# A change to a kernel

A Trainium2 kernel in raw Bass. Each change is traced through the code before it is run; then its result is given, and at the end why.

## The inputs

The reference program's inputs, by name, type and shape:

~~~text
L0_attn_X: float32 [32, 256, 128]
L0_attn_W_q: float32 [256, 128]
L0_attn_W_k: float32 [256, 128]
L0_attn_W_v: float32 [256, 128]
L0_attn_W_o: float32 [128, 256]
L0_attn_lambda_q1: float32 [16, 8]
L0_attn_lambda_k1: float32 [16, 8]
L0_attn_lambda_q2: float32 [16, 8]
L0_attn_lambda_k2: float32 [16, 8]
L0_attn_rms_scale: float32 [16]
L0_ffn_router_w: float32 [8, 128]
L0_ffn_router_b: float32 [8]
L0_ffn_gate_w: float32 [8, 512, 128]
L0_ffn_up_w: float32 [8, 512, 128]
L0_ffn_down_w: float32 [8, 128, 512]
L0_c: float32 [32, 128]
L0_wmod: float32 [128, 768]
~~~

## The kernel

This version passes the check below. Parts that the changes do not touch are left out, as marked.

~~~python
import concourse.bass as bass
from concourse import mybir
from contextlib import ExitStack
import itertools
import numpy as np
F32 = mybir.dt.float32
F32R = mybir.dt.float32r
BF16 = mybir.dt.bfloat16
I32 = mybir.dt.int32
U32 = mybir.dt.uint32
ALU = mybir.AluOpType
ACT = mybir.ActivationFunctionType
AX = mybir.AxisListType
P = 128
NB, SEQ, DIM = 32, 256, 128
NH, DH = 16, 8
NT = SEQ // P
NE, FF = 8, 512
FCH = FF // P
TILES = NB * NT
HU = NH // 2
EPS = 1e-5
# ... lines 23 to 26 left out
LANE = 64
# ... lines 28 to 30 left out
SHIFTS = 2
SHIFT_AT = QK_ROWS + EDGES
ALL_ROWS = SHIFT_AT + SHIFTS
NM_COLS = NT * 2 * SHIFTS * (NH // 2)
Q_SLOTS = (0, 0, 0, 1, 1, 2)
K_RUNS = ((0, 3), (3, 2), (5, 1))
VW = 32
# ... lines 38 to 46 left out
BANK = 512
PAIRS = NH // 2
NBANKS = 3 * PAIRS
SETUP_SILU, SETUP_LAM, SETUP_ROWS, SETUP_DONE = 3, 5, 16, 22
ROUTE_TOP, ROUTE_BOTH, ROUTE_CARRY, ROUTE_ROWS, ROUTE_STEPS = 3, 8, 12, 16, 16
# ... lines 52 to 58 left out
        self.half = c // 2 if pair is None else pair + c // 2
    def plus(self, d):
        return Batch(self.pair_reg, self.c + d)
class Event:
    def __init__(self, sem, per=1):
        self.sem, self.per = sem, per
    def at(self, b, k=None):
        return b.n * self.per + (self.per if k is None else k)
def wait(eng, event, b, k=None):
    if b.static and (b.c < 0 or event.at(b, k) <= 0):
        return
    assert b.c * event.per + (event.per if k is None else k) > 0
    eng.wait_ge(event.sem, event.at(b, k))
def wait_half(eng, event, b):
# ... lines 73 to 75 left out
    eng.wait_ge(event.sem, (b.half + 1) * event.per)
def adaln_block(nc, x, w_qk, w_v, w_o, lambdas, rms_col, router_w, router_b, gate_w, up_w, down_w,
                c_t, w_mod, max_ones, ident, mask_q, before, iota, ramp, pair_no, tile_no, filler, out):
    ctx = ExitStack()
    with ctx:
        def sb(name, shape, dt=F32):
            return ctx.enter_context(nc.sbuf_tensor(name, shape, dt))
# ... lines 83 to 86 left out
        def ev(name, per=1):
            return Event(sem(name), per)
# ... lines 89 to 91 left out
        k_parts = dram("k_parts", [NB, 2, 3, DH, NH, SEQ], BF16)
        max_parts = dram("max_parts", [NB, 2, 2, SHIFTS, HU, SEQ], BF16)
        mod_rows = dram("mod_rows", [NB, 4 * DIM])
# ... lines 95 to 100 stand in the diff
        edge = sb("edge", [1, 2, EDGES, SEQ], BF16)
        beforeb = sb("beforeb", [P, P], BF16)
        onesb = sb("onesb", [P, P], BF16)
# ... lines 104 to 112 left out
        out_scale = sb("out_scale", [P, PAIRS])
# ... lines 114 to 124 left out
        probs = sb("probs", [P, 2, 6, BANK])
# ... lines 126 to 135 left out
        ot = sb("ot", [P, 2, 4, SEQ])
# ... lines 137 to 146 left out
        NV = NT * NH + 2 * NT
# ... lines 148 to 158 left out
        top8i = sb("top8i", [P, NT, 8], U32)
        topf = sb("topf", [P, 2, NT])
        chosen = sb("chosen", [P, 2 * NT, NE])
        both = sb("both", [P, NT, NE], BF16)
# ... lines 163 to 188 left out
        p_out = ps("p_out", [P, 2, SEQ])
# ... lines 190 to 212 left out
        NSAVE = SLOTS + 3
        parts_saved = ev("parts_saved", 16 * NSAVE)
# ... lines 215 to 218 left out
        max_ps = ev("max_ps", NBANKS)
        max_done = ev("max_done", NBANKS)
        nm_step = ev("nm_step", 2 * SHIFTS)
        nm_ps = ev("nm_ps", 2)
        nmt_ready = ev("nmt_ready", 2)
        nm_saved = ev("nm_saved", 2 * 16 * NT)
        nm_loaded = [ev(f"nm_loaded{w}", 32) for w in range(2)]
        exp_ps = ev("exp_ps", NBANKS)
# ... lines 227 to 233 stand in the diff
        o_ready = ev("o_ready")
        osq_ready = ev("osq_ready")
# ... lines 236 to 241 left out
        ont_ready = ev("ont_ready")
        wo_ps = ev("wo_ps")
        attn_scaled = ev("attn_scaled")
        x1_ready = ev("x1_ready")
        stats2 = ev("stats2", NT + NT)
# ... lines 247 to 250 left out
        h2t_ready = ev("h2t_ready")
        lg_ps = ev("lg_ps")
        route = ev("route", ROUTE_STEPS)
# ... lines 254 to 282 left out
        def iterations(eng, body, looped=True):
# ... lines 284 to 290 left out
            with eng.Fori(0, LOOPED // 2) as pair:
                body(Batch(pair, base))
                body(Batch(pair, base + 1))
            for i in range(base + LOOPED, NB + TAIL):
                body(Batch(None, i))
        def settle(eng):
# ... lines 297 to 309 stand in the diff
            for back in range(1, 4 * len(readers)):
                event, k, d = readers[(turn - back) % len(readers)]
                b = i.plus(d + (turn - back) // len(readers))
                if active(b):
                    wait(pe, event, b, k)
                    return
                if b.static and b.c < 0 and back > 3 * len(readers):
                    return
# ... lines 318 to 320 left out
        act_g, hid = (ot[:, j, :, :].rearrange("p (a g) k -> p a (g k)", a=2) for j in range(2))
# ... lines 322 to 357 left out
            def plus(self, d):
                return Tile(self.reg, self.c + d, self.ring)
# ... lines 360 to 381 left out
        def ffn_sp(sp):
# ... lines 383 to 394 left out
            sp.wait_ge(pv_done.sem, PAIRS * NB)
# ... lines 396 to 458 left out
        def ffn_activations(act):
            def body(j):
# ... lines 461 to 465 left out
                if t_active(jd):
# ... lines 467 to 469 left out
                    nc.scalar.activation(rows_out[:, jd.slot, :], p_down, ACT.Copy,
                                         scale=rows_in[:, jd.slot, DIM + 1:DIM + 2]).then_inc(rows_ready, 1)
# ... lines 472 to 479 left out
        def ffn_vector(dve):
            V = nc.vector
            count = [0]
            def step(ins):
                count[0] += 1
                ins.then_inc(tables, 1)
                dve.wait_ge(tables, count[0])
            dve.wait_ge(route.sem, ROUTE_STEPS * NB)
# ... lines 488 to 497 left out
            dve.wait_ge(pv_done.sem, PAIRS * NB)
# ... lines 499 to 509 left out
            def body(j):
# ... lines 511 to 517 left out
                if t_active(j):
# ... lines 519 to 521 left out
                    V.tensor_tensor(hid[:, j.c % 2, :], act_g[:, j.c % 2, :], p_up[:, j.c % 2, :], ALU.mult).then_inc(hid_ready, 1)
# ... lines 523 to 527 left out
            def final(g):
# ... lines 529 to 531 left out
                V.tensor_tensor(fin_out[:, g.slot, :], fin_in[:, g.slot, 0, :], fin_in[:, g.slot, 1, :], ALU.add).then_inc(fin_step, 1)
                dve.wait_ge(fin_step, 2 * g.n + 1)
                fo = fin_out[:, g.slot, :].rearrange("p (b t c) -> p b t c", b=GROUP, c=DIM)
                V.tensor_tensor(fo, fo, fin_gb[:, g.slot, :, :].unsqueeze(2).to_broadcast([P, GROUP, NT, DIM]), ALU.mult).then_inc(fin_step, 1)
            groups(dve, final)
        def ffn_pool(pool):
# ... lines 538 to 548 left out
            def final(g):
                pool.wait_ge(fin_step, 2 * g.n + 2)
                nc.gpsimd.tensor_tensor(fin_out[:, g.slot, :], fin_out[:, g.slot, :],
                                        xres[:, bass.ds(g.n * GROUP * SEQ, GROUP * SEQ)], ALU.add).then_inc(fin_done, 1)
            groups(pool, final)
        @block.sync
        def _(sp):
            for dst, src in ((ct[:], c_t), (w_mod_sb, w_mod)):
                sp.dma_start(dst, src).then_inc(cond_loaded, 16)
            for j in range(4):
                sp.dma_start(lamv[:, j, :], lambdas[j]).then_inc(consts_loaded, 16)
            for dst, src in ((idf[:], ident), (maskf, mask_q), (beforef, before), (iota8[:], iota),
# ... lines 561 to 563 left out
                sp.dma_start(dst, src).then_inc(consts_loaded, 16)
# ... lines 565 to 575 left out
            def body(i):
# ... lines 577 to 592 left out
                if active(b):
                    wait(sp, l_ready, b)
                    for s, part in enumerate(Q_SLOTS):
                        buf = (part_h, part_m, part_l)[part]
                        sp.dma_start(q_parts[bass.ds(b.n, 1), :, s, :, :, :].rearrange("a t d h k -> (a d h) t k"),
                                     buf[:, 0, :].rearrange("p (t k) -> p t k", t=2)
                                     ).then_inc(parts_saved.sem, 16)
                    for part, buf in enumerate((part_h, part_m, part_l)):
# ... lines 601 to 611 stand in the diff
                        sp.wait_ge(mods_saved, 16)
                    wait(sp, h2_step, b.plus(-2))
# ... lines 614 to 616 left out
            def load_unit(b, w):
                slot = 2 * b.par + w
                wait(sp, exp_ps, b.plus(-2), NBANKS // 2 * (w + 1))
                wait(sp, parts_saved, b)
                for t in range(2):
                    sp.dma_start(qt[LANE * t:LANE * t + QK_ROWS, slot, :, :],
                                 q_parts[bass.ds(b.n, 1), t, :, :, w * HU:(w + 1) * HU, :]
                                 .rearrange("a s d h k -> (a s d) h k")).then_inc(unit_loaded[w].sem, 16)
                    for s0, ns in K_RUNS:
                        r0 = LANE * t + s0 * DH
                        sp.dma_start(kt[r0:r0 + ns * DH, slot, :, :],
                                     k_parts[bass.ds(b.n, 1), t, 0:ns, :, w * HU:(w + 1) * HU, :]
                                     .rearrange("a s d h k -> (a s d) h k")).then_inc(unit_loaded[w].sem, 16)
            def move_max(b, w):
                wait(sp, nmt_ready, b, w + 1)
# ... lines 632 to 645 left out
        def _(pe):
# ... lines 647 to 656 left out
            def max_unit(b, n):
                if not active(b):
                    return
                t, k, bank, slot, heads = n % 2, n % 6, n % 2, 2 * b.par + n // (NBANKS // 2), unit_heads(n)
                rows = slice(LANE * t, LANE * t + SHIFT_AT)
                masks = slice(LANE * t, LANE * t + LANE)
                if n in (0, NBANKS // 2):
                    wait(pe, unit_loaded[n // (NBANKS // 2)], b)
                if n >= 2:
                    wait(pe, max_done, b, n - 1)
# ... lines 667 to 673 stand in the diff
                        yield nc.tensor.matmul(p_max[:, bank, j * P:(j + 1) * P], qt[rows, slot, h, 0:P],
# ... lines 675 to 681 stand in the diff
                        m.then_inc(max_ps.sem, 1)
                    yield m
            def exp_unit(b, n):
                if not active(b):
                    return
                t, k, bank, slot, heads = 1 - n % 2, n % 6, n % 3, 2 * b.par + n // (NBANKS // 2), unit_heads(n)
                rows = slice(LANE * t, LANE * t + ALL_ROWS)
                if n in (0, NBANKS // 2):
                    wait(pe, nm_loaded[n // (NBANKS // 2)], b)
                if n >= 3:
                    wait(pe, exp_done, b, n - 2)
# ... lines 693 to 699 stand in the diff
                        m = nc.tensor.matmul(p_exp[:, bank, j * P:(j + 1) * P], kt[rows, slot, h, P:SEQ],
                                             qt[rows, slot, h, P:SEQ], start=True, stop=True)
                    if j == len(heads) - 1:
# ... lines 703 to 706 left out
                    pass
            def outputs(b, g):
# ... lines 709 to 730 stand in the diff
            def project(i, b, j, turn):
                mix_free(pe, i, 0, turn)
# ... lines 733 to 736 left out
            def max_to_rows(i, b, w, turn):
                mix_free(pe, i, 1, turn)
                wait(pe, nm_step, b, SHIFTS * (w + 1))
                settle(pe)
                nc.tensor.transpose(p_mix[:, 1, 0:LANE].bitcast(BF16), nm[:, w, :], idb[:]).then_inc(nm_ps.sem, 1)
            def body(i):
                bA, bV, b1, b2, bC, bW, bR = (i.plus(d) for d in (2, 1, 1, 0, -1, -2, -3))
                for s in range(NH):
                    n = s + s // 2
# ... lines 746 to 752 stand in the diff
                        if g < 0 and active(bC):
                            outputs(bC, g + PAIRS)
                    if s == 0 and active(bA):
                        mix_free(pe, i, 0, 0)
                        wait(pe, xn_ready, bA)
# ... lines 758 to 765 stand in the diff
                                m = nc.tensor.transpose(
                                    p_mix[:, 1, (2 * half + tile) * P:(2 * half + tile + 1) * P],
                                    on_tok[:, tile, half * P:(half + 1) * P], idf[:])
                        m.then_inc(ont_ps.sem, 1)
# ... lines 770 to 777 stand in the diff
                                m = nc.tensor.matmul(p_mix[:, 1, tile * P:(tile + 1) * P],
# ... lines 779 to 794 stand in the diff
                        m.then_inc(h2t_ps.sem, 1)
                    if s == 7 and active(bR):
                        mix_free(pe, i, 1, 5)
                        wait(pe, h2t_ready, bR)
# ... lines 799 to 802 left out
                    if s == 8 and active(bV):
                        mix_free(pe, i, 0, 4)
# ... lines 805 to 809 left out
                    if s == 9 and active(b1):
                        max_to_rows(i, b1, 0, 6)
                    if s == 10 and active(bR):
                        mix_free(pe, i, 1, 7)
                        wait(pe, route, bR, ROUTE_BOTH)
                        nc.tensor.matmul(p_mix[:, 1, 0:2 * NE], beforeb[:], both[:].rearrange("p t e -> p (t e)"),
                                         start=True, stop=False)
                        nc.tensor.matmul(p_mix[:, 1, NE:2 * NE], onesb[:], both[:, 0, :], start=False, stop=True)
                        for tile in range(NT):
# ... lines 819 to 825 stand in the diff
            iterations(pe, body, looped=False)
            ffn_products(pe)
        @block.scalar
        def _(act):
            nc.scalar.preload_act_table_set("natural_log_exp_and_others")
            act.wait_ge(cond_loaded, 32)
            nc.scalar.activation(silu_t[:, 0, :], ct[:], ACT.Exp, scale=-1.0).then_inc(setup_a, 1)
            act.wait_ge(setup_v, SETUP_LAM)
            nc.scalar.activation(lams[:], lams[:], ACT.Exp).then_inc(setup_a, 1)
            for dst, src in ((wg, gate_w), (wu, up_w), (wd, down_w)):
# ... lines 836 to 849 stand in the diff
                if k == 0:
                    wait(act, pv_done, b, 2 * quad - 2) if quad >= 2 else wait(act, pv_done, b.plus(-1), PAIRS + 2 * quad - 2)
                nc.scalar.activation(probs[:, quad % 2, k, :], p_exp[:, n % 3, :], ACT.Exp, scale=SCALE).then_inc(exp_done.sem, 1)
            def copy_max(b, w):
                wait(act, nm_ps, b, w + 1)
                wait(act, nm_saved, b.plus(-1), 16 * (w + 1))
                nc.scalar.copy(nmt[:, w, :], p_mix[0:NM_COLS, 1, 0:LANE].bitcast(BF16)).then_inc(nmt_ready.sem, 1)
            def high_part(b, j):
                wait(act, proj_ps, b, j + 1)
                wait(act, parts_saved, b.plus(-1))
# ... lines 860 to 863 left out
            def body(i):
                bL, bA, bV, b1, b2, bC, bW, bR = (i.plus(d) for d in (3, 2, 1, 1, 0, -1, -2, -3))
                for s in range(NH):
                    if active(b2):
                        exp_bank(b2, s + s // 2)
                        if s % 2:
                            exp_bank(b2, s + s // 2 + 1)
                    if s == 0 and active(bA):
                        wait(act, xt_ps, bA)
                        wait(act, v_ps, bA.plus(-2))
# ... lines 874 to 902 stand in the diff
                        wait(act, v_ps, bV)
                        wait(act, pv_done, bV.plus(-2))
                        nc.scalar.copy(v[:, bV.par, :, :, 0:2 * DH].rearrange("p t h d -> p (t h) d"),
                                       p_mix[:, 0, :].rearrange("p (j d) -> p j d", d=2 * DH)).then_inc(v_ready.sem, 1)
                    if s == 9 and active(b1):
                        copy_max(b1, 0)
                    if s == 10 and active(bR):
                        wait(act, route, bR, ROUTE_TOP)
                        for tile in range(NT):
                            m = nc.scalar.activation(gexp[:, tile:tile + 1], top8[:, tile, 0:1], ACT.Exp,
                                                     scale=-1.0, bias=top8[:, tile, 1:2])
# ... lines 914 to 917 left out
                    if s == 13 and (active(bL) or active(bC) or active(bW)):
                        act.wait_ge(log_done, i.n + LEAD)
                        nc.scalar.activation(root[:], root[:], ACT.Exp, scale=-0.5).then_inc(root_ready, 1)
                    if s == 15 and (active(bL) or active(bW)):
                        act.wait_ge(newton, NEWTON * (i.n + LEAD))
                    if s == 15 and active(bL):
                        wait(act, xt_ps, bL.plus(-1))
                        settle(act)
                        for tile in range(NT):
                            c = NT * NH + tile
                            nc.scalar.activation(xn[:, tile, :], xres[:, bass.ds(bL.n * SEQ + tile * DIM, DIM)], ACT.Identity,
                                                 bias=neg_mr[:, tile:tile + 1], scale=rstd[:, c:c + 1]).then_inc(xn_ready.sem, 1)
                    if s == 15 and active(bW):
                        if not (bW.static and bW.c < 2):
                            wait_half(act, scattered[bW.par], bW.plus(-2))
                        wait(act, h2t_ps, bW.plus(-2))
                        wait(act, h2_copied, bW.plus(-2))
                        settle(act)
                        for tile in range(NT):
                            c = NT * NH + NT + tile
                            nc.scalar.activation(h2[:, bW.par, 0, tile, 0:DIM], xres[:, bass.ds(bW.n * SEQ + tile * DIM, DIM)],
                                                 ACT.Identity, bias=neg_mr[:, NT + tile:NT + tile + 1],
                                                 scale=rstd[:, c:c + 1]).then_inc(xn2_ready.sem, 1)
# ... lines 941 to 943 left out
        def _(dve):
            count = [0]
            def step(ins):
                count[0] += 1
                ins.then_inc(setup_v, 1)
                dve.wait_ge(setup_v, count[0])
# ... lines 950 to 955 stand in the diff
            V.memset(var[:], 1.0)
            dve.wait_ge(setup_a, 1)
            step(V.tensor_scalar(silu_t[:, 0, :], silu_t[:, 0, :], 1.0, None, ALU.add))
            step(V.reciprocal(silu_t[:, 1, :], silu_t[:, 0, :]))
            step(V.tensor_tensor(silu_t[:, 2, :], silu_t[:, 1, :], ct[:], ALU.mult))
            assert count[0] == SETUP_SILU
            dve.wait_ge(consts_loaded, 16 * CONSTS)
            for j in range(2):
                last = V.tensor_tensor(lamv[:, 2 * j, :], lamv[:, 2 * j, :], lamv[:, 2 * j + 1, :], ALU.mult)
# ... lines 965 to 986 left out
            for dst, src in ((0, p_max[0:NB, 0, 0:DIM]), (3, p_max[0:NB, 1, DIM:2 * DIM])):
# ... lines 988 to 991 left out
                step(V.tensor_tensor(mrow[:, dst, :], mtmp[:, 0, :], mtmp[:, 1, :], ALU.mult))
            assert count[0] == SETUP_ROWS
            dve.wait_ge(setup_a, 2)
            step(V.tensor_tensor(neg_lam[:], lams[:, 1, :], lams[:, 0, :], ALU.subtract))
            step(V.tensor_scalar(neg_lam[:], neg_lam[:], -LAMBDA_INIT, None, ALU.add))
            spread = probs[:, 1, 0:2, :].rearrange("p a k -> p (a k)")
# ... lines 998 to 1000 left out
            by_row = spread.rearrange("p (g k) -> p g k", g=PAIRS)
            step(V.tensor_tensor(by_row, by_row, idf[:].unsqueeze(1).to_broadcast([P, PAIRS, P]), ALU.mult))
# ... lines 1003 to 1009 stand in the diff
                V.reduce_max(mx[:, w, tile, t, heads[0]:heads[-1] + 1],
                             p_max[:, bank, :].rearrange("p (h k) -> p h k", h=len(heads)), AX.X,
                             negate=True).then_inc(max_done.sem, 1)
            def minus_max(b, w, k):
                src = mx[:, w].rearrange("p a t h -> p (a t) h")
                parts = nm[:, w, 0:NM_COLS].rearrange("p (a s h) -> p a s h", s=SHIFTS, h=HU)
# ... lines 1016 to 1022 stand in the diff
                ins.then_inc(nm_step.sem, 1)
            def rest_part(b, j):
# ... lines 1025 to 1027 left out
            def normalise(b, w, tile, bank, k):
                n = 2 * w + tile
                src = p_mix[:, bank, :].rearrange("p (h t d) -> p h t d", t=2, d=VW)
                r3 = rec[:].rearrange("p (h t) -> p h t", t=2)
                if k == 0:
                    wait(dve, ot_ps, b, n + 1)
                    wait(dve, on2_ready, b, n) if n else wait(dve, on2_ready, b.plus(-1))
                    V.reciprocal(r3, src[:, :, :, 2 * DH]).then_inc(rec_step.sem, 1)
                if k == 1:
                    wait(dve, rec_step, b, n + 1)
                    wait(dve, o_ready, b.plus(-1))
                    V.tensor_tensor(on2[:, tile, w * HU:(w + 1) * HU].rearrange("p h t d -> p (h t) d"),
                                    p_mix[:, bank, :].rearrange("p (j d) -> p j d", d=VW)[:, :, 0:2 * DH],
                                    rec[:].unsqueeze(2).to_broadcast([P, 2 * HU, 2 * DH]), ALU.mult).then_inc(on2_ready.sem, 1)
            def statistics(b, which, event):
                for tile in range(NT):
                    V.bn_stats(stats[:, which, tile, :], xres[:, bass.ds(b.n * SEQ + tile * DIM, DIM)]).then_inc(event.sem, 1)
            def mean_and_variance(b, which, event, tile):
                wait(dve, event, b, tile + 1)
                settle(dve)
                V.bn_aggr(mvs[:, which, tile, :], stats[:, which, tile, :]).then_inc(event.sem, 1)
            def inverse_roots(i, steps):
                bL, bC, bW = (i.plus(d) for d in (3, -1, -2))
# ... lines 1051 to 1053 left out
                for k in steps:
                    if done + k > 0:
                        dve.wait_ge(newton, done + k)
                    if k == 0:
                        if active(bC):
                            wait(dve, rms_sum, bC)
                        if active(bL):
                            wait(dve, stats1, bL)
                        if active(bW):
                            wait(dve, stats2, bW)
                        V.tensor_scalar(var[:, 0:NT * NH], rms_ss[:], 1.0 / (2 * DH), EPS, ALU.mult, ALU.add)
                        ins = V.tensor_scalar(var[:, NT * NH:NV], mvs[:].rearrange("p w t j -> p (w t) j")[:, :, 1], EPS, None, ALU.add)
                    elif k == 1:
                        dve.wait_ge(root_ready, i.n + LEAD)
                        ins = V.tensor_tensor(nt1[:], root[:], root[:], ALU.mult)
                    elif k == 2:
                        ins = V.scalar_tensor_tensor(nt2[:], nt1[:], -0.5, var[:], ALU.mult, ALU.mult)
                    elif k == 3:
                        if active(bC.plus(-1)):
                            wait(dve, on_ready, bC.plus(-1))
                        if active(bL.plus(-1)):
                            wait(dve, xn_ready, bL.plus(-1))
                        if active(bW.plus(-1)):
                            wait(dve, xn2_ready, bW.plus(-1))
                        ins = V.scalar_tensor_tensor(rstd[:], nt2[:], 1.5, root[:], ALU.add, ALU.mult)
                    else:
                        ins = V.scalar_tensor_tensor(neg_mr[:], mvs[:].rearrange("p w t j -> p (w t) j")[:, :, 0], -1.0,
                                                     rstd[:, NT * NH:NV], ALU.mult, ALU.mult)
                    ins.then_inc(newton, 1)
            def body(i):
                bL, bA, bV, b1, b2, bC, bW, bR = (i.plus(d) for d in (3, 2, 1, 1, 0, -1, -2, -3))
                if i.static and i.c >= NB:
                    if i.c == NB:
                        dve.wait_ge(ffn_w_loaded, 48)
                        dve.wait_ge(exp_ps.sem, NBANKS * NB)
                    for c in range(2):
                        split_weights(dve, 2 * (i.c - NB) + c)
                for s in range(NH):
# ... lines 1092 to 1099 stand in the diff
                        V.tensor_tensor(on_tok[:].rearrange("p t (h d) -> p (t h) d", d=2 * DH), o[:],
                                        rstd[:, 0:NT * NH].unsqueeze(2).to_broadcast([P, NT * NH, 2 * DH]),
# ... lines 1102 to 1108 stand in the diff
                        V.tensor_tensor(xtmp[:], p_mix[:, 1, 0:SEQ].rearrange("p (t c) -> p t c", t=NT),
# ... lines 1110 to 1165 stand in the diff
                        inverse_roots(i, [0])
                        if active(bR):
                            wait(dve, rank_ps, bR)
                            pos = p_mix[:, 1, 0:NT * NE]
                            V.tensor_tensor(pos.rearrange("p (t e) -> p t e", t=NT), pos.rearrange("p (t e) -> p t e", t=NT),
                                            carry[:].unsqueeze(1).to_broadcast([P, NT, NE]), ALU.add).then_inc(route.sem, 1)
                            wait(dve, gexp_ready, bR)
                            V.tensor_scalar(gden[:], gexp[:], 1.0, None, ALU.add).then_inc(route.sem, 1)
                            wait(dve, route, bR, 9)
                            V.tensor_tensor(posm[:].rearrange("p (j t) e -> p j (t e)", j=2),
                                            chosen[:].rearrange("p (j t) e -> p j (t e)", j=2),
                                            pos.unsqueeze(1).to_broadcast([P, 2, NT * NE]), ALU.mult).then_inc(route.sem, 1)
                            V.tensor_tensor(carry[:], carry[:], p_mix[:, 1, 2 * NE:3 * NE], ALU.add).then_inc(route.sem, 1)
                    if s == 12:
                        hrow = h2[:, bR.par].rearrange("p j t r -> p (j t) r")
                        if active(bR):
                            wait(dve, route, bR, 10)
                            V.reciprocal(hrow[:, 0:NT, DIM + 1], gden[:]).then_inc(route.sem, 1)
                            V.tensor_scalar(hrow[:, :, DIM].bitcast(I32), hrow[:, :, DIM].bitcast(I32), float(2 * SEQ), None, ALU.add)
                            wait(dve, route, bR, 11)
                            V.reduce_sum(posf[:], posm[:], AX.X).then_inc(route.sem, 1)
                            wait(dve, route, bR, 13)
# ... lines 1188 to 1197 stand in the diff
                            normalise(b2, 0, 1, 1, k)
                    if active(b1) and s % 2:
                        take_max(b1, n + 1)
# ... lines 1201 to 1203 left out
        def _(pool):
# ... lines 1205 to 1211 left out
            for r in range(EDGES):
                G.memset(edge[:, 0, r, r * P:r * P + LANE], 1.0)
                m = G.memset(edge[:, 1, r, r * P + LANE:(r + 1) * P], NEG)
            m.then_inc(edges_made, 1)
            def mask_bank(b, n):
# ... lines 1217 to 1223 stand in the diff
            def low_part(b, j):
                wait(pool, m_ready, b, j + 1)
                wait(pool, parts_saved, b.plus(-1))
                G.tensor_tensor(part_l[:, j, :], rest[:, j, :], part_m[:, j, :], ALU.subtract).then_inc(l_ready.sem, 1)
            def body(i):
                bA, b2, bC, bW, bR = (i.plus(d) for d in (2, 0, -1, -2, -3))
                for s in range(NH):
                    if active(b2):
# ... lines 1232 to 1238 stand in the diff
                    if s in (4, 6) and active(bA):
                        low_part(bA, (s - 4) // 2)
                    if s == 0 and active(bR):
# ... lines 1242 to 1244 left out
                        G.tensor_tensor(hb, hb, mods[:, bR.par, 1:2, :].to_broadcast([P, NT, DIM]), ALU.mult).then_inc(h2_step.sem, 1)
                    if s == 2 and active(bR):
# ... lines 1247 to 1258 stand in the diff
                    if s in (12, 13, 14, 15) and active(bR):
                        k = s - 12
                        if k == 0:
                            wait(pool, route, bR, ROUTE_ROWS)
                            wait(pool, h2_copied, bR)
                            settle(pool)
# ... lines 1265 to 1317 left out
~~~

## The check

Each version is built for the chip and then run in the instruction-level simulator with its race detector on. The run must end, and the outputs must be finite and agree with the reference within bounds. A version can fail by a data race, a semaphore race, a deadlock, NaN or inf, wrong values, a read of memory that it has not written, or a refusal by the build. The simulator fills memory that was never written with NaN and refuses most reads of bytes that still belong to an earlier tile.

## Change 1, to the kernel above

~~~diff
--- before.py
+++ after.py
@@ -95,6 +95,7 @@
         rows_sorted = dram("rows_sorted", [SORTED_ROWS, RW])
         pair_out = dram("pair_out", [ROUTED, DIM])
         idf = sb("idf", [P, P])
+        ones_col = sb("ones_col", [P, 1])
         idb = sb("idb", [P, P], BF16)
         ids = sb("ids", [P, P], BF16)
         tri4 = sb("tri4", [P, 4, LANE], BF16)
@@ -227,7 +228,7 @@
         exp_done = ev("exp_done", NBANKS)
         masked = ev("masked", NBANKS)
         pv_done = ev("pv_done", PAIRS)
-        ot_ready = ev("ot_ready", PAIRS // 2)
+        ot_ready = ev("ot_ready", PAIRS)
         ot_ps = ev("ot_ps", 4)
         rec_step = ev("rec_step", 4)
         on2_ready = ev("on2_ready", 4)
@@ -297,13 +298,13 @@
             eng.sem_inc(waits_met, 1)
         def unit_heads(n):
             k, h = n % 6, n // 6 % 2 * 4
-            return range(h + 2 * (k // 2), h + 2 * (k // 2) + 2) if k < 4 else range(h, h + 4)
+            return range(h, h + 4) if k < 2 else range(h + 2 * (k // 2) - 2, h + 2 * (k // 2))
         def active(b):
             return not b.static or 0 <= b.c < NB
         MISC0 = [(ht_ready, 1, 2), (r_ready, 1, 2), (r_ready, 2, 2), (on2_ready, 4, -1),
                  (v_ready, 1, 1), (on2_ready, 1, 0)]
-        MISC1 = [(ont_ready, 1, -2), (attn_scaled, 1, -2), (nmt_ready, 2, 0), (on2_ready, 3, -1),
-                 (h2t_ready, 1, -3), (route, 1, -3), (nmt_ready, 1, 1), (route, ROUTE_CARRY, -3),
+        MISC1 = [(nmt_ready, 2, 0), (ont_ready, 1, -2), (attn_scaled, 1, -2), (h2t_ready, 1, -3),
+                 (on2_ready, 3, -1), (route, 1, -3), (nmt_ready, 1, 1), (route, ROUTE_CARRY, -3),
                  (on2_ready, 2, 0)]
         def mix_free(pe, i, bank, turn):
             readers = (MISC0, MISC1)[bank]
@@ -601,11 +602,13 @@
                         sp.dma_start(k_parts[bass.ds(b.n, 1), :, part, :, :, :].rearrange("a t d h k -> (a d h) t k"),
                                      buf[:, 1, :].rearrange("p (t k) -> p t k", t=2)
                                      ).then_inc(parts_saved.sem, 16)
-                    wait(sp, parts_saved, b)
-                    load_unit(b, 0)
                 b = i.plus(1)
                 if active(b):
                     move_max(b, 0)
+                b = i.plus(2)
+                if active(b):
+                    wait(sp, parts_saved, b)
+                    load_unit(b, 0)
                 b = i.plus(-1)
                 if active(b):
                     if b.static and b.c == 0:
@@ -667,7 +670,7 @@
                 else:
                     wait(pe, max_done, b.plus(-1), NBANKS - 1 + n)
                 for j, h in enumerate(heads):
-                    if k < 4:
+                    if k >= 2:
                         yield nc.tensor.matmul(p_max[:, bank, j * SEQ:(j + 1) * SEQ], qt[rows, slot, h, P:SEQ],
                                                kt[rows, slot, h, :], start=(j == 0), stop=False)
                     else:
@@ -675,7 +678,7 @@
                                                kt[rows, slot, h, 0:P], start=(j == 0), stop=False)
                 blocks = p_max[:, bank, :].rearrange("p (j k) -> p j k", j=len(heads))
                 for half in range(2):
-                    c = (P if k < 4 else 0) + LANE * half
+                    c = (P if k >= 2 else 0) + LANE * half
                     m = nc.tensor.matmul(blocks[:, :, c:c + LANE], (idb if half == t else ids)[masks, :],
                                          tri4[masks, 0:len(heads), :], start=False, stop=(half == 1))
                     if half == 1:
@@ -693,7 +696,7 @@
                 else:
                     wait(pe, exp_done, b.plus(-1), NBANKS - 2 + n)
                 for j, h in enumerate(heads):
-                    if k < 4:
+                    if k >= 2:
                         m = nc.tensor.matmul(p_exp[:, bank, j * SEQ:(j + 1) * SEQ], kt[rows, slot, h, 0:P],
                                              qt[rows, slot, h, :], start=True, stop=True)
                     else:
@@ -709,22 +712,21 @@
                 if g == 0:
                     wait(pe, v_ready, b)
                 quad, pair = g // 2, g % 2
-                wait(pe, masked, b, 6 * (quad + 1))
-                if pair == 0:
-                    wait(pe, ot_ready, b, quad) if quad else wait(pe, ot_ready, b.plus(-1))
+                wait(pe, masked, b, 6 * quad + 4 + 2 * pair)
+                wait(pe, ot_ready, b, g - 1) if quad else wait(pe, ot_ready, b.plus(-1), PAIRS - 1 + g)
                 for tile in range(NT):
                     n = SEQ if tile == 0 else P
                     for j in range(4):
                         head, t = j // 2, j % 2
-                        src = (probs[:, quad % 2, 2 * pair + 1 - t, head * SEQ:(head + 1) * SEQ] if tile == 0
-                               else probs[:, quad % 2, 5 - t, (2 * pair + head) * P:(2 * pair + head + 1) * P])
+                        src = (probs[:, quad % 2, 2 * pair + 3 - t, head * SEQ:(head + 1) * SEQ] if tile == 0
+                               else probs[:, quad % 2, 1 - t, (2 * pair + head) * P:(2 * pair + head + 1) * P])
                         m = nc.tensor.matmul(p_out[32 * j:32 * j + 32, pair, SEQ - n:SEQ],
                                              v[:, b.par, tile, 2 * g + head, :], src,
                                              start=(tile == 0), stop=(tile == 1))
                 m.then_inc(pv_done.sem, 1)
             def outputs_to_rows(i, b, w, tile, bank, turn):
                 mix_free(pe, i, bank, turn)
-                wait(pe, ot_ready, b, 2 * (w + 1))
+                wait(pe, ot_ready, b, PAIRS // 2 * (w + 1))
                 for g in range(4):
                     m = nc.tensor.transpose(p_mix[:, bank, g * P:(g + 1) * P], ot[:, w, g, tile * P:(tile + 1) * P], idf[:])
                 m.then_inc(ot_ps.sem, 1)
@@ -746,7 +748,7 @@
                     scores(b1, b2, n)
                     if s % 2:
                         scores(b1, b2, n + 1)
-                    if s % 2:
+                    if s % 2 == 0:
                         g = s // 2 - 2
                         if g >= 0 and active(b2):
                             outputs(b2, g)
@@ -758,8 +760,10 @@
                         for tile in range(NT):
                             m = nc.tensor.transpose(p_mix[:, 0, tile * P:(tile + 1) * P], xn[:, tile, :], idf[:])
                         m.then_inc(xt_ps.sem, 1)
-                    if s == 1 and active(bW):
-                        mix_free(pe, i, 1, 0)
+                    if s == 1 and active(b2):
+                        max_to_rows(i, b2, 1, 0)
+                    if s == 2 and active(bW):
+                        mix_free(pe, i, 1, 1)
                         wait(pe, on_ready, bW)
                         for half in range(2):
                             for tile in range(NT):
@@ -770,8 +774,8 @@
                     if s == 1 and active(bA):
                         wait(pe, ht_ready, bA)
                         project(i, bA, 0, 1)
-                    if s == 2 and active(bW):
-                        mix_free(pe, i, 1, 1)
+                    if s == 3 and active(bW):
+                        mix_free(pe, i, 1, 2)
                         wait(pe, ont_ready, bW)
                         for tile in range(NT):
                             for half in range(2):
@@ -779,16 +783,14 @@
                                                      ont[:, half, tile * P:(tile + 1) * P], wo[:, half, :],
                                                      start=(half == 0), stop=(half == 1))
                         m.then_inc(wo_ps.sem, 1)
-                    if s == 3 and active(b2):
-                        max_to_rows(i, b2, 1, 2)
                     if s == 3 and active(bA):
                         project(i, bA, 1, 2)
-                    if s == 4 and active(bC):
-                        outputs_to_rows(i, bC, 1, 0, 1, 3)
                     if s == 5 and active(bC):
+                        outputs_to_rows(i, bC, 1, 0, 1, 4)
+                    if s == 6 and active(bC):
                         outputs_to_rows(i, bC, 1, 1, 0, 3)
-                    if s == 6 and active(bR):
-                        mix_free(pe, i, 1, 4)
+                    if s == 4 and active(bR):
+                        mix_free(pe, i, 1, 3)
                         wait(pe, h2_step, bR)
                         for tile in range(NT):
                             m = nc.tensor.transpose(p_mix[:, 1, tile * P:(tile + 1) * P], h2[:, bR.par, 0, tile, 0:DIM], idf[:])
@@ -819,7 +821,7 @@
                             m = nc.tensor.matmul(p_mix[:, 1, 2 * NE:3 * NE], onesb[:], both[:, tile, :],
                                                  start=(tile == 0), stop=(tile == NT - 1))
                         m.then_inc(rank_ps.sem, 1)
-                    if s == 12 and active(b2):
+                    if s == 13 and active(b2):
                         outputs_to_rows(i, b2, 0, 0, 0, 5)
                     if s == 14 and active(b2):
                         outputs_to_rows(i, b2, 0, 1, 1, 8)
@@ -836,14 +838,11 @@
                 act.dma_start(dst[:], src).then_inc(ffn_w_loaded, 16)
             act.wait_ge(setup_v, SETUP_DONE)
             act.wait_ge(setup_g, 2)
-            def copy_outputs(b, q):
-                wait(act, pv_done, b, 2 * (q + 1))
-                wait(act, ot_ps, b.plus(-1), 2 * (q // 2 + 1))
-                for k in range(2):
-                    g = 2 * q + k
-                    m = nc.scalar.activation(ot[:, q // 2, 2 * (q % 2) + k, :], p_out[:, k, :], ACT.Copy,
-                                             scale=out_scale[:, g:g + 1])
-                m.then_inc(ot_ready.sem, 1)
+            def copy_outputs(b, g):
+                wait(act, pv_done, b, g + 1)
+                wait(act, ot_ps, b.plus(-1), 2 * (g // 4 + 1))
+                nc.scalar.activation(ot[:, g // 4, g % 4, :], p_out[:, g % 2, :], ACT.Copy,
+                                     scale=out_scale[:, g:g + 1]).then_inc(ot_ready.sem, 1)
             def exp_bank(b, n):
                 quad, k = n // 6, n % 6
                 wait(act, exp_ps, b, n + 1)
@@ -874,29 +873,27 @@
                         nc.scalar.activation(ht[:, bA.par, :], p_mix[:, 0, 0:SEQ], ACT.Identity,
                                              bias=sa_t[:, bass.ds(bA.n, 1)], scale=ca_t[:, bass.ds(bA.n, 1)]
                                              ).then_inc(ht_ready.sem, 1)
-                    if s == 1 and active(bW):
+                    if s == 1 and active(b2):
+                        copy_max(b2, 1)
+                    if s == 2 and active(bW):
                         wait(act, ont_ps, bW)
                         nc.scalar.copy(ont[:].rearrange("p a k -> p (a k)"), p_mix[:, 1, :]).then_inc(ont_ready.sem, 1)
-                    if s in (8, 12) and active(b2):
-                        copy_outputs(b2, (s - 8) // 4)
-                    if s == 0 and active(bC):
-                        copy_outputs(bC, 2)
-                    if s == 4 and active(bC):
-                        copy_outputs(bC, 3)
+                    if s % 2 and s >= 5 and active(b2):
+                        copy_outputs(b2, (s - 5) // 2)
+                    if s in (1, 3) and active(bC):
+                        copy_outputs(bC, PAIRS - 2 + s // 2)
                     if s == 1 and active(bA):
                         high_part(bA, 0)
                     if s == 3 and active(bA):
                         middle_part(bA, 0)
-                    if s == 3 and active(b2):
-                        copy_max(b2, 1)
                     if s == 3 and active(bA):
                         high_part(bA, 1)
                     if s == 5 and active(bA):
                         middle_part(bA, 1)
-                    if s == 6 and active(bR):
+                    if s == 4 and active(bR):
                         wait(act, h2t_ps, bR)
                         nc.scalar.copy(h2t[:], p_mix[:, 1, 0:SEQ]).then_inc(h2t_ready.sem, 1)
-                    if s == 7 and active(bR):
+                    if s == 6 and active(bR):
                         wait(act, h2_step, bR)
                         nc.scalar.copy(h2[:, bR.par, 1, :, 0:DIM], h2[:, bR.par, 0, :, 0:DIM]).then_inc(h2_copied.sem, 1)
                     if s == 8 and active(bV):
@@ -950,6 +947,7 @@
             V = nc.vector
             V.memset(onesb[:], 1.0)
             V.memset(nm[:], 0.0)
+            V.memset(ones_col[:], 1.0)
             V.memset(rstd[:], 1.0)
             V.memset(rms_ss[:], 1.0)
             V.memset(mvs[:], 1.0)
@@ -1003,7 +1001,7 @@
             step(V.reduce_sum(out_scale[:], by_row, AX.X))
             assert count[0] == SETUP_DONE
             def take_max(b, n):
-                w, t, tile, bank, heads = n // (NBANKS // 2), n % 2, int(n % 6 < 4), n % 2, unit_heads(n)
+                w, t, tile, bank, heads = n // (NBANKS // 2), n % 2, int(n % 6 >= 2), n % 2, unit_heads(n)
                 wait(dve, max_ps, b, n + 1)
                 if n in (0, NBANKS // 2):
                     wait(dve, nm_step, b.plus(-1), SHIFTS * (w + 1))
@@ -1016,7 +1014,7 @@
                 if k == 0:
                     wait(dve, max_done, b, NBANKS // 2 * (w + 1))
                     wait(dve, nm_ps, b.plus(-1), w + 1)
-                    ins = V.tensor_copy(parts[:, :, 0, :], src)
+                    ins = V.tensor_scalar(parts[:, :, 0, :], src, ones_col[:, 0:1], None, ALU.mult)
                 else:
                     wait(dve, nm_step, b, SHIFTS * w + 1)
                     ins = V.tensor_tensor(parts[:, :, 1, :], src, parts[:, :, 0, :], ALU.subtract)
@@ -1092,8 +1090,9 @@
                     n = s + s // 2
                     if active(b1):
                         take_max(b1, n)
-                    if s < 2 and active(b2):
-                        minus_max(b2, 1, s)
+                    if s == 0 and active(b2):
+                        minus_max(b2, 1, 0)
+                        minus_max(b2, 1, 1)
                     if s == 0 and active(bW):
                         dve.wait_ge(newton, NEWTON * (i.n + LEAD - 1) - 1)
                         wait(dve, ont_ps, bW.plus(-1))
@@ -1102,7 +1101,7 @@
                                         ALU.mult).then_inc(on_ready.sem, 1)
                     if s == 2 and active(bA):
                         rest_part(bA, 0)
-                    if s == 3 and active(bW):
+                    if s == 4 and active(bW):
                         wait(dve, wo_ps, bW)
                         wait_half(dve, mods_loaded[bW.par], bW)
                         wait(dve, x1_ready, bW.plus(-1))
@@ -1110,56 +1109,56 @@
                                         mods[:, bW.par, 0:1, :].to_broadcast([P, NT, DIM]), ALU.mult).then_inc(attn_scaled.sem, 1)
                     if s == 4 and active(bA):
                         rest_part(bA, 1)
-                    if s == 4 and active(bL):
+                    if s == 5 and active(bL):
                         wait_half(dve, x_loaded[bL.par], bL)
                         settle(dve)
                         statistics(bL, 0, stats1)
-                    if s == 5:
+                    if s == 6:
                         for k in range(2):
                             if active(bC):
                                 normalise(bC, 1, 0, 1, k)
                             if active(bL):
                                 mean_and_variance(bL, 0, stats1, k)
-                    if s == 6 and active(bC):
+                    if s == 7 and active(bC):
                         for k in range(2):
                             normalise(bC, 1, 1, 0, k)
-                    if s == 6 and active(bW):
-                        wait(dve, x1_ready, bW)
-                        settle(dve)
-                        statistics(bW, 1, stats2)
-                    if s == 7 and active(bW):
-                        for tile in range(NT):
-                            mean_and_variance(bW, 1, stats2, tile)
                     if s == 8:
+                        if active(b1):
+                            minus_max(b1, 0, 0)
+                            minus_max(b1, 0, 1)
                         if active(bR):
                             wait(dve, route, bR.plus(-1))
                             wait(dve, lg_ps, bR)
                             V.tensor_tensor(lg[:], p_mix[:, 1, 0:NT * NE].rearrange("p (t e) -> p t e", t=NT),
                                             rb[:].unsqueeze(1).to_broadcast([P, NT, NE]), ALU.add).then_inc(route.sem, 1)
-                        if active(b1):
-                            minus_max(b1, 0, 0)
+                        if active(bW):
+                            wait(dve, x1_ready, bW)
+                            settle(dve)
+                            statistics(bW, 1, stats2)
+                    if s == 9:
                         if active(bR):
                             wait(dve, route, bR, 1)
                             settle(dve)
                             for tile in range(NT):
                                 V.max(top8[:, tile, :], lg[:, tile, :]).then_inc(route.sem, 1)
-                        if active(b1):
-                            minus_max(b1, 0, 1)
+                        if active(bW):
+                            for tile in range(NT):
+                                mean_and_variance(bW, 1, stats2, tile)
                         if active(bR):
                             wait(dve, route, bR, ROUTE_TOP)
                             settle(dve)
                             for tile in range(NT):
                                 V.max_index(top8i[:, tile, :], top8[:, tile, :], lg[:, tile, :]).then_inc(route.sem, 1)
                             wait(dve, route, bR, 5)
-                            V.tensor_copy(topf[:].rearrange("p j t -> p t j"), top8i[:, :, 0:2]).then_inc(route.sem, 1)
+                            V.tensor_scalar(topf[:].rearrange("p j t -> p t j"), top8i[:, :, 0:2], ones_col[:, 0:1], None,
+                                            ALU.mult).then_inc(route.sem, 1)
                             wait(dve, route, bR, 6)
                             V.tensor_tensor(chosen[:], iota8[:].unsqueeze(1).to_broadcast([P, 2 * NT, NE]),
                                             topf[:].rearrange("p j t -> p (j t)").unsqueeze(2).to_broadcast([P, 2 * NT, NE]),
                                             ALU.is_equal).then_inc(route.sem, 1)
-                    if s == 9 and active(bR):
-                        wait(dve, route, bR, 7)
-                        V.tensor_tensor(both[:], chosen[:, 0:NT, :], chosen[:, NT:2 * NT, :], ALU.add).then_inc(route.sem, 1)
-                    if s == 10 and active(bC):
+                            wait(dve, route, bR, 7)
+                            V.tensor_tensor(both[:], chosen[:, 0:NT, :], chosen[:, NT:2 * NT, :], ALU.add).then_inc(route.sem, 1)
+                    if s == 11 and active(bC):
                         wait(dve, osq_ready, bC)
                         V.reduce_sum(rms_ss[:], osq[:], AX.X).then_inc(rms_sum.sem, 1)
                     if s == 11:
@@ -1188,10 +1187,10 @@
                             V.tensor_tensor(hrow[:, NT:2 * NT, DIM + 1], hrow[:, 0:NT, DIM + 1], gexp[:], ALU.mult).then_inc(route.sem, 1)
                             wait(dve, route, bR, 14)
                             V.tensor_copy(idx[:, bR.par, :], posf[:]).then_inc(route.sem, 1)
-                    if s == 13 and active(b2):
-                        normalise(b2, 0, 0, 0, 0)
-                        normalise(b2, 0, 0, 0, 1)
                     if s == 14:
+                        if active(b2):
+                            for k in range(2):
+                                normalise(b2, 0, 0, 0, k)
                         inverse_roots(i, [1, 2, 3, 4])
                     if s == 15 and active(b2):
                         for k in range(2):
@@ -1217,7 +1216,7 @@
                 quad, k = n // 6, n % 6
                 wait(pool, exp_done, b, n + 1)
                 settle(pool)
-                count = 2 if k < 4 else 4
+                count = 4 if k < 2 else 2
                 blocks = probs[:, quad % 2, k, :].rearrange("p (t k) -> p t k", t=count)[:, :, 0:P]
                 G.affine_select(out=blocks, in_=blocks, compare_op=ALU.is_ge, fill=zero, base=0,
                                 pattern=[[0, count], [1, P]], channel_multiplier=-1).then_inc(masked.sem, 1)
@@ -1232,7 +1231,7 @@
                         mask_bank(b2, s + s // 2)
                         if s % 2:
                             mask_bank(b2, s + s // 2 + 1)
-                    if s == 4 and active(bW):
+                    if s == 5 and active(bW):
                         wait(pool, attn_scaled, bW)
                         xb = xres[:, bass.ds(bW.n * SEQ, SEQ)]
                         G.tensor_tensor(xb, xb, xtmp[:].rearrange("p t c -> p (t c)"), ALU.add).then_inc(x1_ready.sem, 1)
@@ -1247,12 +1246,12 @@
                         wait(pool, h2_step, bR, 1)
                         hb = h2[:, bR.par, 0, :, 0:DIM]
                         G.tensor_tensor(hb, hb, mods[:, bR.par, 2:3, :].to_broadcast([P, NT, DIM]), ALU.add).then_inc(h2_step.sem, 1)
-                    if s == 7 and active(bC):
+                    if s == 8 and active(bC):
                         wait(pool, on2_ready, bC)
                         wait(pool, on_ready, bC.plus(-1))
                         a = on2[:].rearrange("p a h t d -> p (a h) t d")
                         G.tensor_tensor(o[:], a[:, :, 0, :], a[:, :, 1, :], ALU.add).then_inc(o_ready.sem, 1)
-                    if s == 8 and active(bC):
+                    if s == 9 and active(bC):
                         wait(pool, o_ready, bC)
                         wait(pool, rms_sum, bC.plus(-1))
                         G.tensor_tensor(osq[:], o[:], o[:], ALU.mult).then_inc(osq_ready.sem, 1)
~~~

### Trace

1. Hunks in order.
 - New SBUF `ones_col` [P,1] F32, 4 bytes per partition.
 - `ot_ready` goes from 4 to 8 per batch.
 - `unit_heads`: k<2 gives four heads, k>=2 gives pairs.
 - `MISC1` is reordered: nmt(2), ont, attn, h2t, on2(3), route, nmt(1), carry, on2(2).
 - sync: `load_unit(b,0)` for i+2 moves after `move_max`.
 - PE: `max_unit`, `exp_unit` and `outputs` follow the new k order; `outputs` runs at even s; MISC turns are renumbered.
 - ACT: `copy_outputs` runs per pair; other slots move.
 - DVE: `ones_col` memset, `take_max`, two `tensor_copy` to `tensor_scalar`, slot moves.
 - Pool: mask count and three slot moves.

2. `unit_heads`. n=0,1 gives h..h+3; k=2,3 gives h+0..h+1; k=4,5 gives h+2..h+3. For n=6..11, h=4; at n=12, `n // 6 % 2` is 0, so h=0 in unit w=1. Old k=4,5 (four heads) are now k=0,1. `max_unit`: k>=2 uses `P:SEQ` queries with width SEQ × 2 heads = 512; k<2 uses P × 4 = 512. `c = (P if k >= 2 else 0)` agrees. In `take_max`, `tile = int(n % 6 >= 2)` is 1 for P:SEQ queries, as before. `exp_unit` k>=2 has keys 0:P against all queries, 2×256; k<2 has keys P:SEQ, 4×128. The mask `count = 4 if k < 2 else 2` matches, and masks the first P of each block.

3. Operands of `outputs`. In `max_unit` t = n%2 and in `exp_unit` t = 1-n%2, so k even means t=1. For tile 0, pair p, bank k = 2p+3-t: p=0, t=1 gives 2 and t=0 gives 3; p=1 gives 4 and 5. For tile 1, 1-t gives 0 for t=1 and 1 for t=0. Column (2p+head)*P lies in the four-head bank. Wait `6*quad+4+2*pair`: pair 0 needs k 0..3, so four masks; pair 1 needs six. Correct.

4. `probs` reuse. ACT at k=0 of quad waits `pv_done` `2*quad-2` for quad>=2, meaning both pairs of quad-2: quad 2 waits for 2 (g=0,1), quad 3 for 4. For quad 0, it waits on the previous batch's 6, quad 1 on 8. Slot quad%2 is safe.

5. `p_out` and `ot`. `outputs(g)` for quad>=1 waits `ot_ready` g-1, i.e. copy of g-2 done: same p_out half `pair`. For g=0, previous batch's `PAIRS-1` = 7 counts, copies 0..6, and g=0 uses pair 0, last copied at g=6. g=1 waits for 8. Does p_out share a bank? [P,2,SEQ] F32 is 2 KiB, exactly one bank, holding both pairs. Previously PE waited until both halves were copied. Now PE writes pair 1 (g=1) in the same bank while ACT reads pair 0 (copy of g=0). Is anything else ordering them? `outputs(1)` needs masked 6, at s two later; ACT `copy_outputs(0)` runs after `pv_done` 1. PE's g=1 waits on the previous `ot_ready` 8 only, not on copy g=0. So a TensorE write and a ScalarE read of one bank × quadrant can overlap. Could allocation place each pair in its own bank? `ps("p_out", [P, 2, SEQ])` is 2×256 F32 contiguous; at any start it is 2 KiB, and a 512-column row aligned to a bank is one bank. p_mix, p_exp and p_max take 2+3+2 banks, and p_out takes the eighth: total 8. So both halves sit in one bank.

6. Could another chain order copy g before products g+1? PE at s=4 runs `outputs(0)`, at s=6 `outputs(1)`. ACT order: at s=5 exp_bank(7), exp_bank(8), then `copy_outputs(b2,0)`. At s=6, ACT runs exp_bank(9). `outputs(1)` waits masked 6, which Pool issues after exp_done 6, ACT exp n=5 at s=3. PE before `outputs(1)`, at s=6, runs `scores(b1,b2,9)`, and `exp_unit(9)` waits `exp_done` n-2 = 7 plus 1 by per-index: `event.at(b, 7)` means seven exps, n=0..6, s=4. Whether `scores` leads with another n is in left-out lines. Even if PE issues a unit ahead, n=10 asks 8 exps, n=0..7, the first of s=5. The copy follows exp_bank(8) in ACT's s=5, so the wait that would cover it is exp_done 10, n=9 after the copy on FIFO ACT. That needs `exp_unit(12)`. PE turns: s=5 `outputs_to_rows` and s=6 `outputs_to_rows(bC,1,1,0,3)` come after `outputs` in the slot, and mix waits at s=4,5 concern `ht`, `r_ready`, h2t and on2, whose ACT readers at s=4 precede s=5 copies. None demands the copy of g=0.

7. Does the converse order occur, PE finishing g=1 before the copy of g=0? On `pv_done`, `copy_outputs(0)` waits only for 1. Nothing holds it till g=1 completes. Thus the pair is unordered on both sides. The Trainium skill's PSUM page says any TensorE write and ScalarE read on one bank × quadrant at once raises the collision, even at disjoint columns. The matmuls here write all four quadrants, 32*j for j in 0..3, and the copy reads all 128 partitions.

8. A second hazard in the same place: `start=(tile == 0)` at columns `SEQ-n:SEQ` of pair 1 clears has-written bits of the bank × quadrant, but pair 0's groups are complete and data stays. Values hold.

9. MISC turns. Bank 1 uses: s=1 t0 (nmt 2), s=2 t1 (ont), s=3 t2 (attn), s=4 t3 (h2t), s=5 t4 (on2 3), s=7 t5 (route), s=9 t6 (nmt 1), s=10 t7 (carry), s=14 t8 (on2 2). All agree with the new list. Bank 0: t3 at s=6, t4 at s=8, t5 at s=13; unchanged order.

10. Remaining moves. `ones_col` is memset by DVE in setup; its first read follows `step` waits and is far later; a [P,1] F32 scalar with a U32 `top8i` input is a plain converted stream. `load_unit(b,0)` repeats its own `parts_saved` wait. `h2_copied` at s=6 precedes the Pool wait at s=12. `osq` at Pool s=9 precedes DVE s=11. `h2t` at PE s=4 waits `h2_step`, given by Pool at s=2. DVE's merged `minus_max` keeps the `nm_step` wait of its k=1 half. No cycle shows in these; `copy_outputs` for g=6,7 runs at s=1,3 of the next turn, after `outputs(bC, 6)` at s=0 and 7 at s=2.

11. Weighing: indices, turns and space come out consistent. The finer `ot_ready` protocol double-buffers halves of a single PSUM bank, so TensorE writes one half while ScalarE may read the other with nothing ordering them. This meets the first batch at g=0/g=1 and recurs. The forecast is a PSUM bank conflict reported by the race detector; the remaining doubt is that the detector might judge by bytes, or that unseen `scores` waits order the pair.

Verdict before the run: it fails with a data race (chance of passing: 27 in 100).

### Result

The version failed with a data race.

~~~text
PsumBankConflict: PSUM bank conflict (core 0): PE WRITE(p_out) and the earlier Activation READ(p_out) both use PSUM bank 5, partitions 0-31, and nothing orders them: the earlier instruction is Activation instruction #44 and engine PE is only synchronized with Activation instructions through #41.
Prior Instruction I-16295 : ACT Activation wait:S[pv_done]>=1 out=[dt.float32@ot_set:[[2048, 128], [1, 256]]] in=[dt.float32@p_out_set:[[512, 128], [1, 256]], 0, dt.float32@out_scale_set:[[8, 128], [1, 1]], 0] func=ActivationFunctionType.Copy  update:S[ot_ready]++1
Current Instruction I-2421 :  PE Matmult wait:S[masked]>=6 out=[dt.float32@p_out_set+256:[[512, 32], [1, 256]]] in=[dt.float32@probs_set+2560:[[6144, 128], [1, 256]], dt.float32@v_set+64:[[2048, 128], [1, 32]]] start_tensor_calc=True stop_tensor_calc=False tile_size=(128, 32) tile_position=(0, 0) 
~~~

## Trying a fix

Step 5 found it: Activation #44, the `pv_done>=1` copy of g=0, reads `p_out` while the `masked>=6` Matmult of g=1 writes `p_out_set+256` in bank 5. PE knows Activation only through #41. Each `outputs(g)` must wait for copy g-1, not g-2.

~~~diff
--- before.py
+++ after.py
@@ -714,5 +714,5 @@
                 quad, pair = g // 2, g % 2
                 wait(pe, masked, b, 6 * quad + 4 + 2 * pair)
-                wait(pe, ot_ready, b, g - 1) if quad else wait(pe, ot_ready, b.plus(-1), PAIRS - 1 + g)
+                wait(pe, ot_ready, b, g) if g else wait(pe, ot_ready, b.plus(-1))
                 for tile in range(NT):
                     n = SEQ if tile == 0 else P
~~~

Count g means copies 0 to g-1 are done, and g=0 waits for all eight of the previous batch, so no copy is left reading the bank. The new risk is a deadlock, but copy g-1 stands at slot 2g+3 and `outputs(g)` at 2g+4, across the batch boundary too. A second fault among the moved slots remains possible. Chance of passing: 82 in 100.

The patched version passed the check.

The run confirms the order that the trace found missing; the patched version was not run on a chip. The patch cures the fault and keeps the copies and `ot_ready` counts per pair. It gives up the overlap of one half's products with the other half's copy, which the shared bank does not allow, since both touch all four of its quadrants. The printed lines show no other place to mend. The slot moves passed only together, so none is proven alone.

## Why change 1 failed

The deciding rule is the Trainium skill's PSUM page's: two engines must be ordered by bank and quadrant, not by address. Before the change, `copy_outputs` waited for both products of a quad, and the `pair == 0` wait held the next quad until both copies were done.

It matters on hardware when the two overlap: that page measures this pairing raising `PSUM_COLLISION`, and colliding readers mostly getting wrong data.

The trace in hindsight. The forecast was right. Step 5 decided it, and step 6 confirmed that the masks and exps reach back only before the copy.

One side remark in step 6 is false: "mix waits at s=4,5 concern `ht`, `r_ready`, h2t and on2". In steady state, turn 3 of bank 1 at s=4 waits `attn_scaled`, and turn 4 at s=5 waits `h2t_ready`; neither waits `ht_ready`, `r_ready` or `on2_ready`. Nor are all the named readers ACT's at s=4: `ht_ready` comes from ACT at s=0, and `on2_ready` from DVE. The same step says that the s=5 `outputs_to_rows` comes after `outputs` in the slot; no `outputs` runs at odd s, and that turn comes before `outputs(1)` at s=6, but its waits concern work that ACT issues before the copy. Its "7 plus 1 by per-index" is a slip: `exp_unit(9)` waits for seven exps, as the step goes on to say. The conclusion stands.

Step 5's bank total rested on left-out allocations, and step 6 left unseen `scores` waits open. The message puts both accesses in bank 5 with nothing ordering them, which settles both doubts for the named pair, though not the total of banks. It also shows that the checker judges two engines' accesses to PSUM by bank and partitions, not by bytes.

To carry over. When a change replaces a wait for a whole PSUM tile with waits per half, check whether the halves share a bank and a 32-partition quadrant. If they do, one engine's access to one half must be ordered with another engine's access to the other, reads and writes alike.
